# A change to a kernel

A Trainium2 kernel in raw Bass. Each change is traced through the code before it is run; then its result is given, and at the end why.

## The inputs

From the reference program:

~~~python
kernel_name = 'mk_lm_tower_d1_tok_ids1024_r4_4e2a29'
~~~

The reference program's inputs, by name, type and shape:

~~~text
x: int32 [4, 512]
L0_tok_weight: float32 [256, 50257]
L0_tok_bias: float32 [256]
L0_attn_x_r: float32 [1, 1, 256]
L0_attn_x_w: float32 [1, 1, 256]
L0_attn_x_k: float32 [1, 1, 256]
L0_attn_x_v: float32 [1, 1, 256]
L0_attn_x_a: float32 [1, 1, 256]
L0_attn_x_g: float32 [1, 1, 256]
L0_attn_w0: float32 [1, 1, 256]
L0_attn_w1: float32 [256, 64]
L0_attn_w2: float32 [64, 256]
L0_attn_a0: float32 [1, 1, 256]
L0_attn_a1: float32 [256, 64]
L0_attn_a2: float32 [64, 256]
L0_attn_v0: float32 [1, 1, 256]
L0_attn_v1: float32 [256, 32]
L0_attn_v2: float32 [32, 256]
L0_attn_g1: float32 [256, 128]
L0_attn_g2: float32 [128, 256]
L0_attn_k_k: float32 [1, 1, 256]
L0_attn_k_a: float32 [1, 1, 256]
L0_attn_r_k: float32 [4, 64]
L0_attn_Wr: float32 [256, 256]
L0_attn_Wk: float32 [256, 256]
L0_attn_Wv: float32 [256, 256]
L0_attn_Wo: float32 [256, 256]
L0_attn_ln_w: float32 [256]
L0_attn_ln_b: float32 [256]
L0_ffn_w_red: float32 [256, 16]
L0_ffn_wg: float32 [8, 16]
L0_ffn_W1: float32 [8, 256, 512]
L0_ffn_b1: float32 [8, 512]
L0_ffn_W2: float32 [8, 512, 256]
L0_ffn_b2: float32 [8, 256]
~~~

## The kernel

This version passes the check below. Parts that the changes do not touch are left out, as marked.

~~~python
import functools
from contextlib import ExitStack
import concourse.bass as bass
from concourse import mybir
F32 = mybir.dt.float32
U32 = mybir.dt.uint32
ALU = mybir.AluOpType
ACT = mybir.ActivationFunctionType
AX = mybir.AxisListType
B, T, C = 4, 512, 256
H, HS = 4, 64
L = 32
TILES = T // L
CH = 2
SLABS = TILES // CH
BLK = CH * B
NT = BLK * L
UN = CH * H
GR = 2 * H
SL = CH * L
E, HID, G = 8, 512, 16
HC = HID // 128
FT = 4
FN = FT * 128
WB, XB = 3, 6
ROUTE = """esum score scan_t more start tiles end base passed start2 place place2 place3 place_int slot_int slot base_no of_tile owner owner2 spare""".split()
SORTED = TILES + E - 1
DECAY = -0.6065306597126334
LIFT, LN2 = 20, 0.6931471805599453
LN_EPS, GN_EPS, KEY_LEAST = 1e-5, 0.00064, 1e-24
ORDER = """Q.X0:0 F.xn:2 P.norm:1 O.red:-1 R.T0:0 Q.T0:0 P.v:1 R.L0:0 Q.X1:0 P.lv:1 R.T1:0 Q.T1:0 P.lwa:1 R.L1:0 F.xT:2 O.yn:-1 N.st:-2
Q.X2:0 P.vga:1 R.T2:0 F.xx:2 Q.T2:0 R.L2:0 P.key:1 P.wup:1 Q.W0:0 O.zT:-1 P.lg:1 N.rs:-2 Q.X3:0 R.T3:0 P.cum:1 P.vc:1 N.lm:-2 P.decay:1 N.xn:-2
R.T6:-1 Q.T3:0 P.rt:1 R.L3:0 Q.A0:0 P.kP:1 P.ar:1 P.tokk:1 P.bP:1 Q.S0:0 R.T4:0 P.k:2 P.M:1 F.stats:3 F.rstd:3 P.q:1 O.out:-1 R.L6:-1 R.L4:0
Q.W1:0 P.g:1 O.add:-1 R.T5:0 Q.A1:0 P.tokb:1 P.masks:1 Q.S1:0 R.L5:0 O.sq:0 P.r:2 R.T7:-2 R.L7:-2 E.norm:0 E.turn:0 E.fold:0""".split()
EARLY = 2
MIXES = ["x_k", "x_r", "x_v", "x_w", "x_a", "x_g"]
HEADED = ["k_k", "k_a", "a0"]
CONSTS = [("ident", 128), ("ones_bd", 128), ("tri", B * SL), ("within", 2 * L), ("pairs", L), ("eye", L), ("low", 4 * L), ("iota", E),
          ("before", 128), ("tile_rows", TILES), ("tile_no", SORTED), ("slots", 128), ("row_no", TILES), ("spare_no", SORTED), ("mixes", 2 * len(MIXES)), ("headed", 2 * len(HEADED)), ("r_k_of", H),
          ("ln_rows", 2 * C)]
def routed(step):
    return ROUTE.index(step) + 1
def turns():
    steps = [(step[:step.index(":")], int(step[step.index(":") + 1:])) for step in ORDER]
    least, most = min(ahead for _, ahead in steps), max(ahead for _, ahead in steps)
    for turn in range(-most, SLABS - least):
        for step, ahead in steps:
            if 0 <= turn + ahead < SLABS:
                yield step, turn + ahead
def build(nc, table, tokens, tok_bias, consts, W, w1, w2, a1, a2, v1, v2, g1, g2, w_red, wg, W1, W2, b2, kept, out):
    ctx = ExitStack()
    with ctx:
        def sem(name):
            return ctx.enter_context(nc.semaphore(name))
        at = [0]
        WORDS = 52000
        arena = ctx.enter_context(nc.sbuf_tensor("arena", [128, WORDS], F32))
        def carve(*dims):
            n = 1
            for d in dims:
                n *= d
            flat = arena[:, at[0]:at[0] + n]
            at[0] += n
            assert at[0] <= WORDS, at[0]
            if len(dims) == 1:
                return flat
            names = "abcdef"[:len(dims)]
            return flat.rearrange(f"p ({' '.join(names)}) -> p {' '.join(names)}",
                                  **{k: d for k, d in zip(names[:-1], dims[:-1])})
# ... lines 70 to 77 left out
        less_k_a, less_mean, vmean, less_least, lifted_least = carve(2), carve(CH), carve(UN), carve(1), carve(1)
        ln_w, ln_b = cst["ln_rows"][:, 0:C], cst["ln_rows"][:, C:2 * C]
        stats = carve(CH, 6)
        stats2 = carve(TILES, 6)
        moments, moments2 = carve(CH, 2), carve(TILES, 2)
        stdev, rstd = carve(CH), carve(CH)
        stdev2, rstd2, less_mean2 = carve(TILES), carve(TILES), carve(TILES)
        eps_ln, eps_gn, lift = carve(1), carve(1), carve(1)
        ids = carve(TILES).bitcast(U32)
        zero_row = carve(C)
        ident = cst["ident"]
# ... lines 89 to 93 left out
        xn = carve(CH, C)
        xT = carve(2, CH + 1, B * L)
        xx = carve(2, NT).rearrange("p a (b t) -> p a b t", b=BLK)
# ... lines 97 to 99 left out
        invp, kP, bP = (carve(GR * SL) for _ in range(3))
        prod = [carve(2, B, SL + 1) for _ in range(2)]
        ar = [carve(2, CH, B, 2 * L) for _ in range(2)]
        state = carve(B, 2, HS)
        v, v2nd, vgate, sig_w, gate, rtv = (carve(CH, C) for _ in range(6))
        vsum, rt = carve(UN), carve(UN)
        vc, gw, qg = ([carve(CH, C) for _ in range(2)] for _ in range(3))
# ... lines 107 to 111 left out
        ysq, yn, z = carve(CH, C), carve(CH, C), carve(CH, C)
        yvar, yrs = carve(UN), carve(UN)
        zT = carve(2, NT)
# ... lines 115 to 142 left out
        ps = ctx.enter_context(nc.psum_tensor("ps", [128, 8, 512], F32))
# ... lines 144 to 154 left out
        block = ctx.enter_context(nc.Block())
        def after(engine, name, n, most=None):
            if n > 0:
                engine.wait_ge(s[name], n if most is None else min(n, most))
        def quarter(b):
            return slice(L * b, L * b + L)
        def half(e):
            return slice(HS * e, HS * e + HS)
        def by_group(x):
            return x.rearrange("p (g c t) -> p g c t", g=GR, c=CH)
        def pair(x, h2):
            return x[:, h2 * NT:(h2 + 1) * NT]
        def chunk(x, h2, c):
            return x[:, h2 * NT + c * 128:h2 * NT + (c + 1) * 128]
        def flat(x):
            return x.rearrange("p a b -> p (a b)")
        def per_unit(x):
            return x.rearrange("p c (h i) -> p (c h) i", h=H)
        @block.sync
        def _(sp):
            sp.dma_start(bias_rows, tok_bias[:, :]).then_inc(s["bias_in"], 16)
            sp.dma_start(all_consts, consts[:, :]).then_inc(s["consts_in"], 16)
            sp.dma_start(w_sb["k"], W[1]).then_inc(s["wk_in"], 16)
            sp.dma_start(w_sb["r"], W[0]).then_inc(s["wr_in"], 16)
            sp.dma_start(w_sb["v"], W[2]).then_inc(s["weights_in"], 16)
            for dst, src in ((v1_sb, v1), (w1_sb, w1), (a1_sb, a1), (g1_sb, g1)):
                sp.dma_start(dst, src[:, :, :]).then_inc(s["weights_in"], 16)
            for dst, src, rows in ((w2_sb, w2, 65), (a2_sb, a2, 128), (v2_sb, v2, 33), (g2_sb, g2, 128)):
                sp.dma_start(dst[0:rows, :], src[:, :]).then_inc(s["weights_in"], 16)
            sp.dma_start(w_sb["o"], W[3]).then_inc(s["weights_in"], 16)
            sp.wait_ge(s["zero_ok"], 1)
            sp.dma_start(kept[0:1, :].rearrange("r (w x) -> r w x", w=2), zero_row[0:1, :].unsqueeze(1).broadcast_to([1, 2, C])).then_inc(s["trash_in"], 16)
            sp.dma_start(wred_sb[0:G, :], w_red[:, :]).then_inc(s["ffn_in"], 16)
            sp.dma_start(wg_sb[0:E, :], wg[:, :]).then_inc(s["ffn_in"], 16)
            def keep(i):
                of = kept[1 + i * CH * 128:1 + (i + 1) * CH * 128, :].rearrange("(c p) (w x) -> p c w x", p=128, w=2)
                sp.wait_ge(s["slab_ok"], i + 1)
                sp.dma_start(of[:, :, 1, :], res[:, i * CH:(i + 1) * CH, :]).then_inc(s["res_kept"], 16)
                sp.wait_ge(s["xn2_ok"], i + 1)
                sp.dma_start(of[:, :, 0, :], xn2[:, i * CH:(i + 1) * CH, :] if i < SLABS - 1 else xn2_last).then_inc(s["xn2_kept"], 16)
            keep(0)
            for e in range(E):
                sp.dma_start(W2_sb[:, e * HC * C:(e + 1) * HC * C], W2[e]).then_inc(s["w2_in"], 16)
            sp.dma_start(b2_sb, b2[:, :]).then_inc(s["b2_in"], 16)
            for i in range(1, SLABS):
                keep(i)
            def load_w(q):
                if q >= WB:
                    sp.wait_ge(s["pre_ok"], q - WB + 1)
                e = sp.value_load(owner[0:1, q:q + 1], min_val=0, max_val=E - 1)
                sp.dma_start(W1_s[q % WB], W1[bass.ds(e, 1)].rearrange("e p x -> (e p) x")).then_inc(s[f"w1_in{q % WB}"], 16)
            sp.wait_ge(s["owner_u"], 1)
            for q in range(SORTED):
                load_w(q)
            for b in range(2):
                sp.wait_ge(s[f"o_out{b}"], 16 * ((SORTED + 1 - b) // 2))
        @block.gpsimd
        def _(pool):
            P = nc.gpsimd
            pool.dma_start(ids, tokens[:, :]).then_inc(s["ids_in"], 16)
            pool.wait_ge(s["ids_in"], 16)
            for t in range(TILES):
                pool.indirect_dma_start(out=res[:, t, :], out_offset=None, in_=table[:, :],
                                        in_offset=bass.IndirectOffsetOnAxis(ap=ids[:, t:t + 1], axis=0)
                                        ).then_inc(s[f"rows_in{t // CH}" if t < 2 * CH else "rows_in"], 16)
            pool.wait_ge(s["consts_in"], 16)
            pool.wait_ge(s["bias_in"], 16)
            def emit(step, i):
                n, par = i + 1, i % 2
                if step == "F.stats":
                    pool.wait_ge(s["biased"], n)
                    rows = res[:, i * CH:(i + 1) * CH, :]
                    P.tensor_tensor(rows, rows, bias_rows.unsqueeze(1).broadcast_to([128, CH, C]), ALU.add).then_inc(s["res_ok"], 1)
                elif step == "P.lv":
                    pool.wait_ge(s["v_ok"], n)
                    P.tensor_tensor(v2nd, v, v, ALU.subtract).then_inc(s["vd_ok"], 1)
                elif step == "P.vga":
                    pool.wait_ge(s["vg_ok"], n)
                    pool.wait_ge(s["vd_ok"], n)
                    P.tensor_tensor(v2nd, v2nd, vgate, ALU.mult).then_inc(s["vs_ok"], 1)
                    pool.wait_ge(s["vs_ok"], n)
                    P.tensor_tensor(v2nd, v2nd, v, ALU.add).then_inc(s["v2_ok"], 1)
                elif step == "P.g":
                    P.tensor_tensor(gw[par], gate, ln_w.unsqueeze(1).broadcast_to([128, CH, C]), ALU.mult)
                elif step == "P.vc":
                    pool.wait_ge(s["vmean_ok"], n)
                    P.tensor_tensor(per_unit(vc[par]), per_unit(v2nd), vmean.unsqueeze(2).broadcast_to([128, UN, HS]), ALU.subtract).then_inc(s["vc_ok"], 1)
                elif step == "P.q":
                    pool.wait_ge(s["rt_ok"], n)
                    P.tensor_tensor(per_unit(rtv), per_unit(v2nd), rt.unsqueeze(2).broadcast_to([128, UN, HS]), ALU.mult).then_inc(s["rtv_ok"], 1)
                    pool.wait_ge(s["rtv_ok"], n)
                    P.tensor_tensor(rtv, rtv, ln_b.unsqueeze(1).broadcast_to([128, CH, C]), ALU.add).then_inc(s["rtvb_ok"], 1)
                    pool.wait_ge(s["rtvb_ok"], n)
                    pool.wait_ge(s["g_ok"], n)
                    P.tensor_tensor(qg[par], rtv, gate, ALU.mult)
                elif step == "O.yn":
                    pool.wait_ge(s["yn_ok"], n)
                    P.tensor_tensor(yn, yn, gw[par], ALU.mult).then_inc(s["yg_ok"], 1)
                    pool.wait_ge(s["yg_ok"], n)
                    P.tensor_tensor(z, yn, qg[par], ALU.add).then_inc(s["z_ok"], 1)
            for step, i in turns():
                emit(step, i)
            def fetch(q):
                pool.indirect_dma_start(out=x_s[q % XB].rearrange("p w x -> p (w x)"), out_offset=None, in_=kept[:, :],
                                        in_offset=bass.IndirectOffsetOnAxis(ap=rows_u[:, q:q + 1], axis=0)
                                        ).then_inc(s[f"xs_in{q % XB}"], 16)
            pool.wait_ge(s["trash_in"], 16)
            pool.wait_ge(s["xn2_kept"], 16 * SLABS)
            pool.wait_ge(s["res_kept"], 16 * SLABS)
            pool.wait_ge(s["lists_ok"], 1)
            for q in range(XB):
                fetch(q)
            pool.wait_ge(s["lists_ok"], 3)
            for q in range(SORTED):
                pool.wait_ge(s["o2_ok"], q + 1)
                if q + XB < SORTED:
                    fetch(q + XB)
# ... lines 272 to 274 left out
        def _(act):
            A = nc.scalar
# ... lines 277 to 279 left out
            def emit(step, i):
                n, par = i + 1, i % 2
                if step == "F.rstd":
                    act.wait_ge(s["mom1_ok"], n)
                    A.activation(stdev[:, 0:CH], moments[:, 0:CH, 1], ACT.Ln, bias=eps_ln).then_inc(s["sd1_ok"], 1)
                    act.wait_ge(s["sd1_ok"], n)
                    A.activation(rstd[:, 0:CH], stdev[:, 0:CH], ACT.Exp, scale=-0.5).then_inc(s["rstd1_ok"], 1)
                elif step == "F.xn":
                    act.wait_ge(s["lessm_ok"], n)
# ... lines 289 to 291 left out
                elif step == "F.xT":
                    after(act, "mix_ok", 6 * i)
                    A.copy(xT[:, :, 0, :], xT[:, :, CH, :]).then_inc(s["xT_carry"], 1)
                    act.wait_ge(s["xT_carry"], n)
                    act.wait_ge(s["xT_ps"], n)
                    A.copy(xT[:, :, 1:CH + 1, :], ps[:, 0, :].rearrange("p (a c t) -> p a c t", a=2, c=CH)).then_inc(s["xT_ok"], 1)
                elif step == "P.k":
                    act.wait_ge(s["k_ps"], n)
# ... lines 300 to 309 left out
                elif step == "P.v":
                    A.preload_act_table_set("sigmoid_and_others")
                    act.wait_ge(s["v_ps"], n)
                    A.copy(flat(v), ps[:, 3, :]).then_inc(s["v_ok"], 1)
                elif step == "P.lv":
                    act.wait_ge(s["lv_ps"], n)
# ... lines 316 to 320 left out
                elif step == "P.vga":
# ... lines 322 to 328 left out
                    last.then_inc(s["t1_ok"], 1)
                    A.activation(flat(vgate), ps[:, 2, :], ACT.Sigmoid).then_inc(s["vg_ok"], 1)
                elif step == "P.wup":
                    act.wait_ge(s["wup_ps"], n)
                    A.activation(flat(sig_w), ps[:, 3, :], ACT.Sigmoid).then_inc(s["sig_ok"], 1)
                elif step == "P.lg":
                    act.wait_ge(s["lg_ps"], n)
                    A.activation(low_g, ps[:, 0, 0:NT], ACT.Sigmoid)
                    A.preload_act_table_set("natural_log_exp_and_others")
                elif step == "P.g":
                    act.wait_ge(s["g_ps"], n)
                    A.copy(flat(gate), ps[:, 0, :]).then_inc(s["g_ok"], 1)
                elif step == "P.decay":
                    act.wait_ge(s["cum_ps"], n)
                    for h2 in range(2):
                        last = A.activation(prod[par][:, h2, :, 1:SL + 1].rearrange("p b (c t) -> p c b t", c=CH),
                                            pair(ps[:, 2, :], h2).rearrange("p (c b t) -> p c b t", c=CH, b=B), ACT.Exp, scale=DECAY)
                    last
                    A.activation(invp, ps[:, 2, :], ACT.Exp, scale=-DECAY).then_inc(s["invp_ok"], 1)
                elif step == "P.norm":
                    act.wait_ge(s["nrm_ps"], n)
# ... lines 350 to 354 left out
                elif step == "P.rt":
                    act.wait_ge(s["rt_ps"], n)
                    after(act, "rtv_ok", i)
                    A.copy(rt, ps[:, 1, 0:UN]).then_inc(s["rt_ok"], 1)
                elif step == "P.tokk":
                    act.wait_ge(s["tokk_ps"], n)
# ... lines 361 to 413 left out
                elif step == "O.zT":
                    act.wait_ge(s["zT_ps"], n)
                    A.copy(flat(zT), ps[:, 7, :]).then_inc(s["zT_ok"], 1)
            for step, i in turns():
                emit(step, i)
# ... lines 419 to 421 left out
            def copy_x(q):
                b = q % 2
                act.wait_ge(s["xsT_ps"], q + 1)
                if q >= 2:
                    act.wait_ge(s["h_ps"], q - 1)
                nc.scalar.copy(x_sT[b], ps[:, b, 0:256].rearrange("p (a t) -> p a t", a=2)).then_inc(s["xsT_ok"], 1)
            def gelu_h(q):
                act.wait_ge(s["pre_ok"], q + 1)
                nc.scalar.activation(hT[q % 2], h_pre[q % 2], ACT.Gelu).then_inc(s["act_ok"], 1)
# ... lines 431 to 439 left out
        def _(dve):
            V = nc.vector
# ... lines 442 to 459 left out
            dve.wait_ge(s["consts_in"], 16)
            V.tensor_scalar(less_k_a, head_of["k_a"], -1.0, 1.0, ALU.mult, ALU.add).then_inc(s["zeroed"], 1)
            dve.wait_ge(s["bias_in"], 16)
            state_by = state.rearrange("p (b e) h i -> p e b (h i)", e=2)
            ps_state = ps[:, 6:8, 0:C].rearrange("p e (b x) -> p e b x", b=2)
            def mixed(j):
                for p in range(2):
                    last = V.scalar_tensor_tensor(out=mix[j % 3][:, p, :], in0=xx[:, p].rearrange("p b t -> p (b t)"),
                                                  scalar=mixed_by[MIXES[j]][:, p:p + 1],
                                                  in1=xT[:, p, 1:CH + 1, :].rearrange("p c t -> p (c t)"),
                                                  op0=ALU.mult, op1=ALU.add)
                return last
            def emit(step, i):
                n, par = i + 1, i % 2
                t_m, u_m = tu[par][:, 0], tu[par][:, 1]
                if step == "F.stats":
                    dve.wait_ge(*((s["rows_in"], 16 * (TILES - 2 * CH)) if i > 1 else (s[f"rows_in{i}"], 16 * CH)))
                    V.tensor_tensor(xn, res[:, i * CH:(i + 1) * CH, :], bias_rows.unsqueeze(1).broadcast_to([128, CH, C]), ALU.add).then_inc(s["biased"], 1)
                    dve.wait_ge(s["biased"], n)
                    for c in range(CH):
                        last = V.bn_stats(stats[:, c, :], xn[:, c, :])
                    last.then_inc(s["stats1_ok"], 1)
                    dve.wait_ge(s["stats1_ok"], n)
                    for c in range(CH):
                        last = V.bn_aggr(moments[:, c, :], stats[:, c, :])
                    last.then_inc(s["mom1_ok"], 1)
                elif step == "F.xn":
                    dve.wait_ge(s["rstd1_ok"], n)
                    V.scalar_tensor_tensor(out=less_mean, in0=moments[:, 0:CH, 0], scalar=-1.0, in1=rstd[:, 0:CH], op0=ALU.mult, op1=ALU.mult).then_inc(s["lessm_ok"], 1)
                elif step == "F.xx":
                    dve.wait_ge(s["xT_ok"], n)
                    xb = xT.rearrange("p a c (b t) -> p a (c b) t", t=L)
                    V.tensor_tensor(xx[:, :, :, 1:L], xb[:, :, B:B + BLK, 0:L - 1], xb[:, :, B:B + BLK, 1:L], ALU.subtract)
                    V.tensor_tensor(xx[:, :, :, 0:1], xb[:, :, 0:BLK, L - 1:L], xb[:, :, B:B + BLK, 0:1], ALU.subtract).then_inc(s["xx_ok"], 1)
                    dve.wait_ge(s["xx_ok"], n)
                    mixed(0).then_inc(s["mix_ok"], 1)
                    mixed(1).then_inc(s["mix_ok"], 1)
                elif step == "P.k":
                    mixed(2).then_inc(s["mix_ok"], 1)
                elif step == "P.r":
                    dve.wait_ge(s["k_ps"], n)
                    mixed(3).then_inc(s["mix_ok"], 1)
                elif step == "P.v":
                    dve.wait_ge(s["r_ps"], n)
                    mixed(4).then_inc(s["mix_ok"], 1)
                elif step == "P.lv":
                    dve.wait_ge(s["lv_ps"], n)
                    mixed(5).then_inc(s["mix_ok"], 1)
                elif step == "P.key":
                    V.tensor_tensor(kk, kk, inv, ALU.mult).then_inc(s["key_ok"], 1)
                    dve.wait_ge(s["t1_ok"], n)
                    V.tensor_tensor(k, k, t1, ALU.mult).then_inc(s["key_ok"], 1)
                    dve.wait_ge(s["key_ok"], 3 * i + 1)
                    V.scalar_tensor_tensor(out=bn, in0=kk, scalar=-1.0, in1=iclr, op0=ALU.mult, op1=ALU.mult).then_inc(s["key_ok"], 1)
                    dve.wait_ge(s["key_ok"], 3 * i + 2)
                    V.tensor_tensor(rk, r, k, ALU.mult).then_inc(s["rk_ok"], 1)
                elif step == "P.ar":
                    for part, src in enumerate((kk, r)):
                        for h2 in range(2):
                            upto = prod[par][:, h2, :, part:SL + part].rearrange("p b (c t) -> p c b t", c=CH)
                            last = V.tensor_tensor(ar[par][:, h2, :, :, part * L:(part + 1) * L], pair(src, h2).rearrange("p (c b t) -> p c b t", c=CH, b=B),
                                                   upto, ALU.mult)
                    last.then_inc(s["ar_ok"], 1)
                elif step == "P.kP":
                    dve.wait_ge(s["invp_ok"], n)
                    V.tensor_tensor(kP, k, invp, ALU.mult).then_inc(s["kP_ok"], 1)
                elif step == "P.bP":
                    V.tensor_tensor(bP, bn, invp, ALU.mult).then_inc(s["bP_ok"], 1)
                elif step == "P.vc":
                    dve.wait_ge(s["v2_ok"], n)
                    V.reduce_sum(vsum, per_unit(v2nd), axis=AX.X).then_inc(s["vsum_ok"], 1)
                    dve.wait_ge(s["vsum_ok"], n)
                    V.tensor_scalar(vmean, vsum, 1.0 / HS, None, ALU.mult).then_inc(s["vmean_ok"], 1)
                elif step == "P.masks":
                    dve.wait_ge(s["m_ps"], n)
                    within = cst["within"].unsqueeze(1).broadcast_to([128, UN, 2 * L])
                    t_0, u_0 = tu[par][:, 0], tu[par][:, 1]
                    V.tensor_tensor(n_b[par], ps[:, 2, :].rearrange("p (u x) -> p u x", u=UN), within, ALU.mult).then_inc(s["nb_ok"], 1)
                    dve.wait_ge(s["nb_ok"], n)
                    V.tensor_tensor(t_0, n_b[par][:, :, 0:L], cst["pairs"].unsqueeze(1).broadcast_to([128, UN, L]), ALU.mult).then_inc(s["t0_ok"], 1)
                    V.tensor_tensor(m_k[par], ps[:, 3, :].rearrange("p (u x) -> p u x", u=UN), within, ALU.mult)
                    dve.wait_ge(s["t0_ok"], 2 * i + 1)
                    V.tensor_tensor(t_0, t_0, cst["eye"].unsqueeze(1).broadcast_to([128, UN, L]), ALU.add).then_inc(s["t0_ok"], 1)
                    dve.wait_ge(s["t0_ok"], 2 * i + 2)
                    V.transpose(flat(u_0), flat(t_0)).then_inc(s["u_ok"], 1)
                elif step == "Q.X0":
                    dve.wait_ge(s["x_ps"], 4 * i + 1)
                    V.tensor_tensor(y_t, ps[:, 4, 0:UN * L].rearrange("p (u t) -> p u t", u=UN),
                                    cst["low"][:, 0 * L:1 * L].unsqueeze(1).broadcast_to([128, UN, L]), ALU.mult).then_inc(s["x_ok"], 1)
                elif step == "Q.T0":
                    dve.wait_ge(s["t_ps"], 4 * i + 1)
                    V.tensor_tensor(flat(t_m), ps[:, 6, 0:UN * L], flat(t_m), ALU.add).then_inc(s["t_ok"], 1)
                    dve.wait_ge(s["t_ok"], 4 * i + 1)
                    V.transpose(flat(u_m), flat(t_m)).then_inc(s["u_ok"], 1)
                elif step == "Q.X1":
                    dve.wait_ge(s["x_ps"], 4 * i + 2)
                    V.tensor_tensor(y_t, ps[:, 4, 0:UN * L].rearrange("p (u t) -> p u t", u=UN),
                                    cst["low"][:, 1 * L:2 * L].unsqueeze(1).broadcast_to([128, UN, L]), ALU.mult).then_inc(s["x_ok"], 1)
                elif step == "Q.T1":
                    dve.wait_ge(s["t_ps"], 4 * i + 2)
                    V.tensor_tensor(flat(t_m), ps[:, 6, 0:UN * L], flat(t_m), ALU.add).then_inc(s["t_ok"], 1)
                    dve.wait_ge(s["t_ok"], 4 * i + 2)
                    V.transpose(flat(u_m), flat(t_m)).then_inc(s["u_ok"], 1)
                elif step == "Q.X2":
                    dve.wait_ge(s["x_ps"], 4 * i + 3)
                    V.tensor_tensor(y_t, ps[:, 4, 0:UN * L].rearrange("p (u t) -> p u t", u=UN),
                                    cst["low"][:, 2 * L:3 * L].unsqueeze(1).broadcast_to([128, UN, L]), ALU.mult).then_inc(s["x_ok"], 1)
                elif step == "Q.T2":
                    dve.wait_ge(s["t_ps"], 4 * i + 3)
                    V.tensor_tensor(flat(t_m), ps[:, 6, 0:UN * L], flat(t_m), ALU.add).then_inc(s["t_ok"], 1)
                    dve.wait_ge(s["t_ok"], 4 * i + 3)
                    V.transpose(flat(u_m), flat(t_m)).then_inc(s["u_ok"], 1)
                elif step == "Q.X3":
                    dve.wait_ge(s["x_ps"], 4 * i + 4)
                    V.tensor_tensor(y_t, ps[:, 3, 0:UN * L].rearrange("p (u t) -> p u t", u=UN),
                                    cst["low"][:, 3 * L:4 * L].unsqueeze(1).broadcast_to([128, UN, L]), ALU.mult).then_inc(s["x_ok"], 1)
                elif step == "Q.T3":
                    dve.wait_ge(s["t_ps"], 4 * i + 4)
                    V.tensor_tensor(flat(t_m), ps[:, 6, 0:UN * L], flat(t_m), ALU.add).then_inc(s["t_ok"], 1)
                elif step == "Q.S0":
                    dve.wait_ge(s["s_ps"], 2 * i + 1)
                    V.tensor_tensor(state_by, ps_state, state_by, ALU.add).then_inc(s["s_ok0"], 1)
                elif step == "Q.S1":
                    dve.wait_ge(s["s_ps"], 2 * i + 2)
                    V.tensor_tensor(state_by, ps_state, state_by, ALU.add).then_inc(s["s_sum"], 1)
                    dve.wait_ge(s["s_sum"], n)
                    whole = prod[par][:, :, :, SL:SL + 1].rearrange("p h b x -> p b h x").broadcast_to([128, B, 2, HS])
                    V.tensor_tensor(state, state, whole, ALU.mult).then_inc(s["s_ok1"], 1)
                elif step == "O.red":
                    dve.wait_ge(s["ysq_ok"], n)
                    V.reduce_sum(yvar, per_unit(ysq), axis=AX.X).then_inc(s["yvar_ok"], 1)
                elif step == "O.yn":
                    dve.wait_ge(s["yrs_ok"], n)
                    V.scalar_tensor_tensor(out=per_unit(yn), in0=ps[:, 5, :].rearrange("p (u x) -> p u x", u=UN), scalar=1.0,
                                           in1=yrs.unsqueeze(2).broadcast_to([128, UN, HS]), op0=ALU.mult, op1=ALU.mult).then_inc(s["yn_ok"], 1)
                elif step == "O.add":
                    dve.wait_ge(s["res_ok"], n)
                    dve.wait_ge(s["o_ps"], n)
                    rows = res[:, i * CH:(i + 1) * CH, :].rearrange("p t c -> p (t c)")
                    V.tensor_tensor(rows, ps[:, 7, :], rows, ALU.add).then_inc(s["slab_ok"], 1)
                elif step == "N.st":
                    dve.wait_ge(s["slab_ok"], n)
# ... lines 602 to 666 left out
            V.scalar_tensor_tensor(out=start_t, in0=base_e.unsqueeze(2).broadcast_to([128, E, TILES]), scalar=128.0, in1=start_t,
                                   op0=ALU.mult, op1=ALU.add).then_inc(s["route"], 1)
            dve.wait_ge(s["route"], routed("start2"))
            V.tensor_tensor(place_e, ps[:, 4, 0:128].rearrange("p (t e) -> p t e", e=E), start_t.rearrange("p e t -> p t e"),
                            ALU.add).then_inc(s["route"], 1)
            dve.wait_ge(s["route"], routed("place"))
            V.tensor_tensor(place_e, place_e, onehot, ALU.mult).then_inc(s["route"], 1)
# ... lines 674 to 681 left out
            dve.wait_ge(s["route"], routed("slot"))
            V.tensor_tensor(first_f, place_f, slot_f, ALU.subtract).then_inc(s["route"], 1)
            dve.wait_ge(s["route"], routed("base_no"))
            V.scalar_tensor_tensor(out=of_tile, in0=cst["tile_no"].unsqueeze(1).broadcast_to([128, TILES, SORTED]), scalar=128.0,
                                   in1=first_f.unsqueeze(2).broadcast_to([128, TILES, SORTED]), op0=ALU.mult, op1=ALU.is_equal).then_inc(s["route"], 1)
            dve.wait_ge(s["route"], routed("of_tile"))
            V.tensor_tensor(wanted[:, :, 0, :], of_tile, cst["row_no"].unsqueeze(2).broadcast_to([128, TILES, SORTED]), ALU.mult)
            V.tensor_tensor(wanted[:, :, 1, :], of_tile, score.unsqueeze(2).broadcast_to([128, TILES, SORTED]), ALU.mult).then_inc(s["wanted_ok"], 1)
            for t in range(0, TILES, FT):
                V.tensor_tensor(at_slot[:, t:t + FT, :], cst["slots"].unsqueeze(1).broadcast_to([128, FT, 128]),
                                slot_f[:, t:t + FT].unsqueeze(2).broadcast_to([128, FT, 128]), ALU.is_equal).then_inc(s["slot_ok"], 1)
            V.reduce_sum(owner_f, passed, axis=AX.X).then_inc(s["route"], 1)
            dve.wait_ge(s["route"], routed("owner"))
            V.tensor_scalar(owner_f, owner_f, float(E - 1), None, ALU.min).then_inc(s["route"], 1)
            dve.wait_ge(s["route"], routed("owner2"))
            V.tensor_copy(owner, owner_f).then_inc(s["owner_u"], 1)
# ... lines 698 to 701 left out
            dve.wait_ge(s["route"], routed("spare"))
            V.tensor_tensor(out_u, ps[:, 5, 0:SORTED], spare_f, ALU.add).then_inc(s["lists_ok"], 1)
            def pre(q):
                b = q % 2
                dve.wait_ge(s["h_ps"], q + 1)
                V.tensor_tensor(h_pre[b], ps[:, 2 + b, :].rearrange("p (m t) -> p m t", m=HC),
                                W1_s[q % WB][:, 2 * HID:2 * HID + HC].unsqueeze(2).broadcast_to([128, HC, 128]), ALU.add).then_inc(s["pre_ok"], 1)
            def result(q):
                b = q % 2
                e = dve.value_load(owner[0:1, q:q + 1], min_val=0, max_val=E - 1)
                dve.wait_ge(s["o2_ps"], q + 1)
                V.tensor_tensor(o_b[b], ps[:, 6 + b, 0:C], b2_sb[:, bass.ds(e * C, C)], ALU.add).then_inc(s["ob_ok"], 1)
                dve.wait_ge(s["ob_ok"], q + 1)
                if q >= 2:
                    dve.wait_ge(s[f"o_out{b}"], 16 * (q // 2))
                V.scalar_tensor_tensor(out=o_s[b], in0=o_b[b], scalar=row_score[:, q:q + 1], in1=x_s[q % XB][:, 1, :], op0=ALU.mult,
                                       op1=ALU.add).then_inc(s["o2_ok"], 1)
            dve.wait_ge(s["b2_in"], 16)
            dve.wait_ge(s["lists_ok"], 2)
# ... lines 721 to 726 left out
        def _(pe):
# ... lines 728 to 732 left out
            def headed(w, src, bank):
                for h2 in range(2):
                    for kt in range(2):
                        last = mul(pair(ps[:, bank, :], h2), w[:, kt, h2 * 128:(h2 + 1) * 128], src[:, kt, :], start=kt == 0, stop=kt == 1)
                return last
            def by_token(w, src, bank):
                for c in range(CH):
                    for kt in range(2):
                        last = mul(ps[:, bank, c * C:(c + 1) * C], src[:, kt, c * 128:(c + 1) * 128], w[:, kt, :], start=kt == 0, stop=kt == 1)
                return last
            def up_by_token(w, src, bank, rows):
                for c in range(CH):
                    last = mul(ps[:, bank, c * C:(c + 1) * C], src[0:rows, c * 128:(c + 1) * 128], w[0:rows, :], start=True, stop=True)
                return last
            def to_tokens(src, bank):
                for c in range(CH):
                    for h2 in range(2):
                        last = nc.tensor.transpose(ps[:, bank, c * C + h2 * 128:c * C + (h2 + 1) * 128], chunk(src, h2, c), ident)
                return last
            def emit(step, i):
                n, par = i + 1, i % 2
                t_m, u_m = tu[par][:, 0], tu[par][:, 1]
                if step == "F.xT":
                    pe.wait_ge(s["xn_ok"], n)
                    after(pe, "lv_ok", i)
                    for p in range(2):
                        for c in range(CH):
                            last = nc.tensor.transpose(ps[:, 0, p * NT + c * 128:p * NT + (c + 1) * 128], xn[:, c, p * 128:(p + 1) * 128], ident)
                    last.then_inc(s["xT_ps"], 1)
                elif step == "P.k":
                    if i == 0:
                        pe.wait_ge(s["wk_in"], 16)
                    pe.wait_ge(s["mix_ok"], 6 * i + 1)
                    after(pe, "rt_ok", i)
                    headed(w_sb["k"], mix[0], 1).then_inc(s["k_ps"], 1)
                elif step == "P.r":
                    if i == 0:
                        pe.wait_ge(s["wr_in"], 16)
                    pe.wait_ge(s["mix_ok"], 6 * i + 2)
                    after(pe, "nb_ok", i)
                    headed(w_sb["r"], mix[1], 2).then_inc(s["r_ps"], 1)
                elif step == "P.v":
                    if i == 0:
                        pe.wait_ge(s["weights_in"], 16 * 10)
                    pe.wait_ge(s["mix_ok"], 6 * i + 3)
                    by_token(w_sb["v"], mix[2], 3).then_inc(s["v_ps"], 1)
                elif step == "P.lv":
                    if i == EARLY + 2:
                        pe.wait_ge(s["wl_ok"], 1)
                    for kt in range(2):
                        last = mul(ps[0:32, 0, 0:NT], v1_sb[:, kt, :], mix[2][:, kt, :], start=kt == 0, stop=kt == 1)
                    last.then_inc(s["lv_ps"], 1)
                elif step == "P.lwa":
                    pe.wait_ge(s["mix_ok"], 6 * i + 5)
                    pe.wait_ge(s["nmax_ok"], n)
                    for kt in range(2):
                        mul(ps[0:64, 1, 0:NT], w1_sb[:, kt, :], mix[0][:, kt, :], start=kt == 0, stop=kt == 1)
                        last = mul(ps[64:128, 1, 0:NT], a1_sb[:, kt, :], mix[1][:, kt, :], start=kt == 0, stop=kt == 1)
                    last.then_inc(s["lwa_ps"], 1)
                elif step == "P.vga":
                    pe.wait_ge(s["la_ok"], n)
                    for c in range(CH):
                        mul(ps[:, 2, c * C:(c + 1) * C], low_v[0:33, c * 128:(c + 1) * 128], v2_sb[0:33, :], start=True, stop=True)
                        last = mul(pair(ps[:, 1, :], c), a2_sb[64:128, c * 128:(c + 1) * 128], low_a[64:128, :], start=True, stop=True)
                    last.then_inc(s["vga_ps"], 1)
                elif step == "P.wup":
                    up_by_token(w2_sb, low_w, 3, 65).then_inc(s["wup_ps"], 1)
                elif step == "P.lg":
                    after(pe, "xT_ok", i + 2, 1 * SLABS)
                    for kt in range(2):
                        last = mul(ps[:, 0, 0:NT], g1_sb[:, kt, :], mix[2][:, kt, :], start=kt == 0, stop=kt == 1)
                    last.then_inc(s["lg_ps"], 1)
                elif step == "P.g":
                    pe.wait_ge(s["tokk_ok"], n)
                    up_by_token(g2_sb, low_g, 0, 128).then_inc(s["g_ps"], 1)
                elif step == "P.cum":
                    pe.wait_ge(s["sig_ok"], n)
                    for h2 in range(2):
# ... lines 811 to 816 left out
                    mul(ps[:, 1, :], cst["ones_bd"], ksq, start=True, stop=True).then_inc(s["nrm_ps"], 1)
                elif step == "P.rt":
                    pe.wait_ge(s["rk_ok"], n)
                    for c in range(CH):
                        for h2 in range(2):
                            last = mul(ps[:, 1, c * H + 2 * h2:c * H + 2 * h2 + 2], chunk(rk, h2, c), r_k_of[:, 2 * h2:2 * h2 + 2], start=True, stop=True)
                    last.then_inc(s["rt_ps"], 1)
                elif step == "P.tokk":
                    pe.wait_ge(s["kP_ok"], n)
                    to_tokens(kP, 0).then_inc(s["tokk_ps"], 1)
                elif step == "P.tokb":
                    after(pe, "kk_ok", i + 2, 1 * SLABS)
                    to_tokens(bP, 1).then_inc(s["tokb_ps"], 1)
                elif step == "P.M":
                    pe.wait_ge(s["bP_ok"], n)
                    for hp in range(2):
                        for part, (src, bank) in enumerate(((bP, 2), (kP, 3))):
                            if hp:
                                pe.wait_ge(s["m_half"], 2 * i + part + 1)
                            for c in range(CH):
                                for h in (hp, hp + 2):
                                    for b in range(B):
                                        u = c * H + h
                                        last = mul(ps[quarter(b), bank, u * 2 * L:(u + 1) * 2 * L], chunk(src, h // 2, c)[half(hp), quarter(b)],
                                                   ar[par][half(hp), h // 2, c, b, :], start=True, stop=True)
# ... lines 842 to 901 left out
                elif step == "Q.W0":
                    pe.wait_ge(s["vc_ok"], n)
                    for part, bank, at in ((0, 4, 0), (L, 5, 0 * C)):
                        for h in range(H):
# ... lines 906 to 1093 left out
            def up_x(q):
                b = q % 2
                pe.wait_ge(s[f"xs_in{q % XB}"], 16 * (q // XB + 1))
                if q >= 2:
                    pe.wait_ge(s["xsT_ok"], q - 1)
                for p in range(2):
                    last = nc.tensor.transpose(ps[:, b, p * 128:(p + 1) * 128], x_s[q % XB][:, 0, p * 128:(p + 1) * 128], ident)
                last.then_inc(s["xsT_ps"], 1)
            def up_h(q):
                b = q % 2
                pe.wait_ge(s[f"w1_in{q % WB}"], 16 * (q // WB + 1))
                pe.wait_ge(s["xsT_ok"], q + 1)
                if q >= 2:
                    pe.wait_ge(s["pre_ok"], q - 1)
                for m in range(HC):
                    for p in range(2):
                        last = mm(ps[:, 2 + b, m * 128:(m + 1) * 128], W1_s[q % WB][:, p * HID + m * 128:p * HID + (m + 1) * 128], x_sT[b][:, p, :],
                                  start=p == 0, stop=p == 1)
                last.then_inc(s["h_ps"], 1)
            def down_h(q, e):
                b = q % 2
                pe.wait_ge(s["act_ok"], q + 1)
                if q >= 2:
                    pe.wait_ge(s["ob_ok"], q - 1)
                for m in range(HC):
                    last = mm(ps[:, 6 + b, 0:C], hT[b][:, m, :], W2_sb[:, bass.ds(e * (HC * C) + m * C, C)], start=m == 0, stop=m == HC - 1)
                last.then_inc(s["o2_ps"], 1)
# ... lines 1121 to 1131 left out
def kernel(**inputs):
# ... lines 1133 to 1136 left out
    P = "L0_attn_"
    def two(w):
        return np.ascontiguousarray(w.reshape(2, 128, -1).transpose(1, 0, 2))
# ... lines 1140 to 1185 left out
    args = [nc.dram_tensor(name, value.shape, mybir.dt.from_np(value.dtype), kind="ExternalInput").ap()
            for name, value in arrays.items()]
    args.append(nc.dram_tensor("kept", (TILES * 128 + 1, 2 * C), F32, kind="Internal").ap())
    args.append(nc.dram_tensor("out", ((TILES + SORTED) * 128 + 1, C), F32, kind="ExternalOutput").ap())
# ... lines 1190 to 1193 left out
~~~

## The check

Each version is built for the chip and then run in the instruction-level simulator with its race detector on. The run must end, and the outputs must be finite and agree with the reference within bounds. A version can fail by a data race, a semaphore race, a deadlock, NaN or inf, wrong values, a read of memory that it has not written, or a refusal by the build. The simulator fills memory that was never written with NaN and refuses most reads of bytes that still belong to an earlier tile.

## Change 1, to the kernel above

~~~diff
--- before.py
+++ after.py
@@ -32,6 +32,12 @@
 Q.X2:0 P.vga:1 R.T2:0 F.xx:2 Q.T2:0 R.L2:0 P.key:1 P.wup:1 Q.W0:0 O.zT:-1 P.lg:1 N.rs:-2 Q.X3:0 R.T3:0 P.cum:1 P.vc:1 N.lm:-2 P.decay:1 N.xn:-2
 R.T6:-1 Q.T3:0 P.rt:1 R.L3:0 Q.A0:0 P.kP:1 P.ar:1 P.tokk:1 P.bP:1 Q.S0:0 R.T4:0 P.k:2 P.M:1 F.stats:3 F.rstd:3 P.q:1 O.out:-1 R.L6:-1 R.L4:0
 Q.W1:0 P.g:1 O.add:-1 R.T5:0 Q.A1:0 P.tokb:1 P.masks:1 Q.S1:0 R.L5:0 O.sq:0 P.r:2 R.T7:-2 R.L7:-2 E.norm:0 E.turn:0 E.fold:0""".split()
+FIRST = """P.norm:1 P.v:1 P.lv:1 P.lwa:1 P.vga:1 P.key:1 P.wup:1 P.lg:1 P.cum:1 P.decay:1 F.xn:2 P.kP:1 P.ar:1 P.bP:1 F.xT:2 P.vc:1 P.rt:1 P.tokk:1 F.xx:2 P.M:1 P.q:1
+P.k:2 P.tokb:1 P.masks:1 F.stats:3 F.rstd:3 P.g:1 P.r:2""".split()
+LAST = """Q.X0:0 F.xn:2 P.norm:1 O.red:-1 R.T0:0 Q.T0:0 P.v:1 R.L0:0 Q.X1:0 P.lv:1 R.T1:0 Q.T1:0 P.lwa:1 R.L1:0 F.xT:2 O.yn:-1 N.st:-2
+Q.X2:0 P.vga:1 R.T2:0 F.xx:2 Q.T2:0 R.L2:0 P.key:1 P.wup:1 Q.W0:0 O.zT:-1 P.lg:1 N.rs:-2 Q.X3:0 R.T3:0 P.cum:1 P.vc:1 N.lm:-2 P.decay:1 N.xn:-2
+R.T6:-1 Q.T3:0 P.rt:1 R.L3:0 Q.A0:0 P.kP:1 P.ar:1 P.tokk:1 P.bP:1 Q.S0:0 R.T4:0 P.k:2 P.M:1 F.stats:3 F.rstd:3 P.q:1 O.out:-1 R.L6:-1 R.L4:0
+Q.W1:0 P.g:1 O.add:-1 R.T5:0 Q.A1:0 P.tokb:1 P.masks:1 Q.S1:0 R.L5:0 O.sq:0 P.r:2 R.T7:-2 R.L7:-2 E.norm:0 E.turn:0 E.fold:0""".split()
 EARLY = 2
 MIXES = ["x_k", "x_r", "x_v", "x_w", "x_a", "x_g"]
 HEADED = ["k_k", "k_a", "a0"]
@@ -41,12 +47,12 @@
 def routed(step):
     return ROUTE.index(step) + 1
 def turns():
-    steps = [(step[:step.index(":")], int(step[step.index(":") + 1:])) for step in ORDER]
-    least, most = min(ahead for _, ahead in steps), max(ahead for _, ahead in steps)
-    for turn in range(-most, SLABS - least):
-        for step, ahead in steps:
-            if 0 <= turn + ahead < SLABS:
-                yield step, turn + ahead
+    first, middle, last = ([(step[:step.index(":")], int(step[step.index(":") + 1:])) for step in order] for order in (FIRST, ORDER, LAST))
+    ahead = [n for _, n in first + middle + last]
+    for turn in range(-max(ahead), SLABS - min(ahead)):
+        for step, n in first if turn < 0 else middle if turn < SLABS - 1 else last:
+            if 0 <= turn + n < SLABS:
+                yield step, turn + n
 def build(nc, table, tokens, tok_bias, consts, W, w1, w2, a1, a2, v1, v2, g1, g2, w_red, wg, W1, W2, b2, kept, out):
     ctx = ExitStack()
     with ctx:
@@ -172,6 +178,7 @@
             return x.rearrange("p c (h i) -> p (c h) i", h=H)
         @block.sync
         def _(sp):
+            sp.dma_start(ids, tokens[:, :]).then_inc(s["ids_in"], 16)
             sp.dma_start(bias_rows, tok_bias[:, :]).then_inc(s["bias_in"], 16)
             sp.dma_start(all_consts, consts[:, :]).then_inc(s["consts_in"], 16)
             sp.dma_start(w_sb["k"], W[1]).then_inc(s["wk_in"], 16)
@@ -211,7 +218,6 @@
         @block.gpsimd
         def _(pool):
             P = nc.gpsimd
-            pool.dma_start(ids, tokens[:, :]).then_inc(s["ids_in"], 16)
             pool.wait_ge(s["ids_in"], 16)
             for t in range(TILES):
                 pool.indirect_dma_start(out=res[:, t, :], out_offset=None, in_=table[:, :],
@@ -228,7 +234,7 @@
                 elif step == "P.lv":
                     pool.wait_ge(s["v_ok"], n)
                     P.tensor_tensor(v2nd, v, v, ALU.subtract).then_inc(s["vd_ok"], 1)
-                elif step == "P.vga":
+                elif step == "P.vga" and i > 0:
                     pool.wait_ge(s["vg_ok"], n)
                     pool.wait_ge(s["vd_ok"], n)
                     P.tensor_tensor(v2nd, v2nd, vgate, ALU.mult).then_inc(s["vs_ok"], 1)
@@ -236,7 +242,7 @@
                     P.tensor_tensor(v2nd, v2nd, v, ALU.add).then_inc(s["v2_ok"], 1)
                 elif step == "P.g":
                     P.tensor_tensor(gw[par], gate, ln_w.unsqueeze(1).broadcast_to([128, CH, C]), ALU.mult)
-                elif step == "P.vc":
+                elif step == "P.vc" and i > 0:
                     pool.wait_ge(s["vmean_ok"], n)
                     P.tensor_tensor(per_unit(vc[par]), per_unit(v2nd), vmean.unsqueeze(2).broadcast_to([128, UN, HS]), ALU.subtract).then_inc(s["vc_ok"], 1)
                 elif step == "P.q":
@@ -526,10 +532,19 @@
                 elif step == "P.bP":
                     V.tensor_tensor(bP, bn, invp, ALU.mult).then_inc(s["bP_ok"], 1)
                 elif step == "P.vc":
+                    if i == 0:
+                        dve.wait_ge(s["vg_ok"], 1)
+                        dve.wait_ge(s["vd_ok"], 1)
+                        V.tensor_tensor(v2nd, v2nd, vgate, ALU.mult).then_inc(s["vs_ok"], 1)
+                        dve.wait_ge(s["vs_ok"], 1)
+                        V.tensor_tensor(v2nd, v2nd, v, ALU.add).then_inc(s["v2_ok"], 1)
                     dve.wait_ge(s["v2_ok"], n)
                     V.reduce_sum(vsum, per_unit(v2nd), axis=AX.X).then_inc(s["vsum_ok"], 1)
                     dve.wait_ge(s["vsum_ok"], n)
                     V.tensor_scalar(vmean, vsum, 1.0 / HS, None, ALU.mult).then_inc(s["vmean_ok"], 1)
+                    if i == 0:
+                        dve.wait_ge(s["vmean_ok"], 1)
+                        V.tensor_tensor(per_unit(vc[par]), per_unit(v2nd), vmean.unsqueeze(2).broadcast_to([128, UN, HS]), ALU.subtract).then_inc(s["vc_ok"], 1)
                 elif step == "P.masks":
                     dve.wait_ge(s["m_ps"], n)
                     within = cst["within"].unsqueeze(1).broadcast_to([128, UN, 2 * L])
@@ -744,6 +759,9 @@
                 for c in range(CH):
                     last = mul(ps[:, bank, c * C:(c + 1) * C], src[0:rows, c * 128:(c + 1) * 128], w[0:rows, :], start=True, stop=True)
                 return last
+            def fill(count):
+                for _ in range(2 * count):
+                    mul(ps[:, 6, 0:128], ident, ident, start=True, stop=True)
             def to_tokens(src, bank):
                 for c in range(CH):
                     for h2 in range(2):
@@ -753,6 +771,14 @@
                 n, par = i + 1, i % 2
                 t_m, u_m = tu[par][:, 0], tu[par][:, 1]
                 if step == "F.xT":
+                    if i == 0:
+                        fill(10)
+                        pe.wait_ge(s["biased"], 1)
+                        fill(1)
+                        pe.wait_ge(s["mom1_ok"], 1)
+                        fill(1)
+                        pe.wait_ge(s["rstd1_ok"], 1)
+                        fill(1)
                     pe.wait_ge(s["xn_ok"], n)
                     after(pe, "lv_ok", i)
                     for p in range(2):
~~~

### Trace

**Step 1. The diff in its order.**
- New lists `FIRST` and `LAST`, beside `ORDER`.
- `turns()` uses `FIRST` for `turn < 0`, `ORDER` for turns 0 to `SLABS - 2`, `LAST` afterwards. Pool, ACT, DVE and PE all walk this one generator.
- The load of `ids` moves from the Pool queue to the SP queue; semaphore `ids_in`.
- Pool skips `P.vga` and `P.vc` for slab 0 (`v2nd`, `vc[0]`; `vs_ok`, `v2_ok`, `vc_ok`).
- DVE does that work inside `P.vc` when `i == 0`.
- PE gains `fill`, matmuls of `ident` into bank 6, columns 0 to 127.
- PE `F.xT` for slab 0 gains fills and waits on `biased`, `mom1_ok`, `rstd1_ok`.

**Step 2. The range of turns.** `TILES` = 512/32 = 16, so `SLABS` = 8. The offsets run from -2 to 3, so turns run from -3 to 9, as before. For a negative turn only steps with an offset of 1 or more can give a valid slab. `ORDER` has 28 such steps, and `FIRST` lists 28: P.norm, P.v, P.lv, P.lwa, P.vga, P.key, P.wup, P.lg, P.cum, P.decay, F.xn, P.kP, P.ar, P.bP, F.xT, P.vc, P.rt, P.tokk, F.xx, P.M, P.q, P.k, P.tokb, P.masks, F.stats, F.rstd, P.g, P.r. None is missing or doubled. `LAST` reads word for word like `ORDER`. So only turns -3, -2 and -1 change their order.

**Step 3. The `ids` load.** The Pool still has `pool.wait_ge(s["ids_in"], 16)` before the first gather, and a DMA's full count of 16 means that all its data landed, as the Trainium skill's DMA page states. One DMA raises `ids_in`. The move is ordered by that wait.

**Step 4. Slab 0 on the DVE.** Pool `P.lv` writes `v2nd` and raises `vd_ok`. The DVE waits `vg_ok` 1 and `vd_ok` 1, multiplies, waits `vs_ok` 1, adds `v`, then waits `v2_ok` 1 before `reduce_sum`. The subtraction into `vc[0]` follows `dve.wait_ge(s["vmean_ok"], 1)`. Each same-engine read after write has its semaphore. Does a second engine racing on `vs_ok` matter? Pool's slab 1 increments are in turn 0. Before its `P.vga` there, Pool has to pass `P.q` of slab 0, which waits `rt_ok`, `rtv_ok` and `g_ok`. Its `P.lv` of slab 1 waits `v_ok` 2. For `v2nd` itself, Pool `P.q` of slab 0 reads it by `per_unit(v2nd)`. PE `P.rt` waits `rk_ok`, which does not by itself prove that the DVE's `v2_ok` was reached. On the DVE, `P.key` raises `rk_ok` before `P.vc` starts, so the Pool could read `v2nd` in `P.q` with only `rt_ok` behind it. In the old code Pool's own wait on `v2_ok` was not needed, because Pool passed `vmean_ok` in `P.vc`; that wait is now skipped for slab 0. What else could order it? `g_ok` comes after the first instruction of `P.q`, so it does not help. `P.rt` is after `P.vc` in `FIRST`, but PE and ACT have no printed wait in `P.rt` on the DVE's `P.vc`. On PE, `P.rt` follows `F.xT` of slab 1, which waits `xn_ok` 2; the DVE's `F.xn` feeds that and precedes `P.vc`. So a race is a real possibility here, provided the run gets this far.

**Step 5. The fills.** `ident` is a const, loaded under `consts_in`. Whether PE waits for it before `fill(10)` would stand in lines 728 to 732, which are left out. The later waits are fed by DVE and ACT: `biased` 1 and `mom1_ok` 1 come from `F.stats` in turn -3, `rstd1_ok` 1 from ACT's `F.rstd` in turn -3, and PE reaches `F.xT` of slab 0 in turn -2. None of these producers needs PE first. Bank 6 is next written by PE itself in turn 0; nothing reads the fills. These do not cycle.

**Step 6. Turn -2 on PE.** Slab 0 does `F.xT`, then `P.k` and `P.r`. `xT_ps` reaches 1. ACT copies, and `xT_ok` reaches 1. DVE `F.xx` waits `xT_ok` 1 and raises `mix_ok` to 2, then 3 at `P.k` and 4 at `P.r`. `P.k` waits `mix_ok` 1, `P.r` waits 2. All are met.

**Step 7. Turn -1 on PE, looking for waits that reach ahead.** Two PE steps wait for the next slab: `P.lg` and `P.tokb`. `P.tokb` of slab 0 has `after(pe, "kk_ok", i + 2, 1 * SLABS)`, so `kk_ok` 2, which by its name and use belongs to `P.k` of slab 1; `FIRST` puts `P.k:2` before `P.tokb:1`, as `ORDER` does. For `P.lg` the line is `after(pe, "xT_ok", i + 2, 1 * SLABS)`. With i = 0 it is `wait_ge(xT_ok, min(2, 8))`, that is 2. Who brings `xT_ok` to 2? The printed increment is ACT's `A.copy(xT[:, :, 1:CH + 1, :], ...).then_inc(s["xT_ok"], 1)`, one per slab. F.xx's `dve.wait_ge(s["xT_ok"], n)` agrees with that count. The slab 1 copy follows `act.wait_ge(s["xT_ps"], 2)`, and `xT_ps` 2 is raised by PE's transposes in `F.xT` with i = 1.

**Step 8. Where PE issues those transposes.** `F.xT:2` with slab 1 falls in turn -1. In `ORDER` it precedes `P.lg:1` (`P.lwa:1 R.L1:0 F.xT:2 ... P.lg:1`), so the old wait was satisfiable. In `FIRST` the sequence is `P.lg:1 P.cum:1 P.decay:1 F.xn:2 P.kP:1 P.ar:1 P.bP:1 F.xT:2`. PE therefore stops at `P.lg` of slab 0 for a count that only its own later `F.xT` of slab 1 can lead to. A wait on PE's stream holds all that follows, so the transposes are never issued. No diff line alters the `P.lg` wait.

**Step 9. Does another engine rescue it?** ACT at `P.lg` waits `lg_ps` 1, which PE has not raised, so ACT stops there too, before `F.xn` of slab 1. The DVE passes `P.key` and stops at `P.kP`, waiting `invp_ok`. Pool reaches `P.q` of slab 0 and waits `rt_ok`. Nobody raises `xT_ok`. The cycle holds on every schedule, and the possible race of Step 4 lies beyond it, since `P.rt` is never issued.

**Step 10. Weighing.** The stop in turn -1 is certain: PE waits for `xT_ok` 2 in `P.lg` before issuing the transposes for it. The unordered `v2nd` read is only possible and is not reached. The unseen `consts_in` wait for the fills is the one thing that could be met earlier. The forecast is a deadlock.

Verdict before the run: it deadlocks (chance of passing: 3 in 100).

### Result

The version failed with a data race.

~~~text
RaceCondition: Single-core race (core 0)
READ(arena) without proper synchronization with prior op WRITE(arena) which is Activation instruction #16, but this READ is only synchronized with Activation instructions through #10.
Prior Instruction I-886 : ACT Activation wait:S[lnk_ok]>=1 out=[dt.float32@arena_set+17041:[[52000, 128], [1, 512]]] in=[dt.float32@arena_set+17041:[[52000, 128], [1, 512]], dt.float32@arena_set+5952:[[52000, 128], [1, 1]], -0.5, 0] func=ActivationFunctionType.Exp 
Current Instruction I-1731 : DVE TensorTensor out=[dt.float32@arena_set+15505:[[52000, 128], [1, 512]]] in=[dt.float32@arena_set+15505:[[52000, 128], [1, 512]], dt.float32@arena_set+17041:[[52000, 128], [1, 512]]] op=AluOpType.mult  update:S[key_ok]++1
~~~

## Trying a fix

The DVE multiply at arena 15505 by 17041 opens `P.key` (`kk`, `inv`). ACT's Exp writes `inv` as Activation #16; the DVE has seen ACT only through #10. `ORDER` puts `F.xx:2`, with its `xT_ok` wait, between `P.norm:1` and `P.key:1`; `FIRST` puts it after. The existing `t1_ok` wait must precede the multiply: ACT raises it in `P.vga`, after `P.norm`. `FIRST` loses three more orders. `P.lg` waits `xT_ok` 2 before `F.xT` of slab 1 (Steps 7 to 9); that wait also covers `mix[2]`, so the steps must move. Pool's `P.q` lacks `v2_ok` for slab 0 (Step 4). `P.g` now follows `P.tokb`, so the next `P.lv` likely overwrites bank 0 without knowing that `gate` was copied; it needs `g_ok`.

~~~diff
--- before.py
+++ after.py
@@ -33,5 +33,5 @@
 R.T6:-1 Q.T3:0 P.rt:1 R.L3:0 Q.A0:0 P.kP:1 P.ar:1 P.tokk:1 P.bP:1 Q.S0:0 R.T4:0 P.k:2 P.M:1 F.stats:3 F.rstd:3 P.q:1 O.out:-1 R.L6:-1 R.L4:0
 Q.W1:0 P.g:1 O.add:-1 R.T5:0 Q.A1:0 P.tokb:1 P.masks:1 Q.S1:0 R.L5:0 O.sq:0 P.r:2 R.T7:-2 R.L7:-2 E.norm:0 E.turn:0 E.fold:0""".split()
-FIRST = """P.norm:1 P.v:1 P.lv:1 P.lwa:1 P.vga:1 P.key:1 P.wup:1 P.lg:1 P.cum:1 P.decay:1 F.xn:2 P.kP:1 P.ar:1 P.bP:1 F.xT:2 P.vc:1 P.rt:1 P.tokk:1 F.xx:2 P.M:1 P.q:1
+FIRST = """P.norm:1 P.v:1 P.lv:1 P.lwa:1 P.vga:1 P.key:1 P.wup:1 F.xn:2 F.xT:2 P.lg:1 P.cum:1 P.decay:1 P.kP:1 P.ar:1 P.bP:1 P.vc:1 P.rt:1 P.tokk:1 F.xx:2 P.M:1 P.q:1
 P.k:2 P.tokb:1 P.masks:1 F.stats:3 F.rstd:3 P.g:1 P.r:2""".split()
 LAST = """Q.X0:0 F.xn:2 P.norm:1 O.red:-1 R.T0:0 Q.T0:0 P.v:1 R.L0:0 Q.X1:0 P.lv:1 R.T1:0 Q.T1:0 P.lwa:1 R.L1:0 F.xT:2 O.yn:-1 N.st:-2
@@ -247,4 +247,5 @@
                     P.tensor_tensor(per_unit(vc[par]), per_unit(v2nd), vmean.unsqueeze(2).broadcast_to([128, UN, HS]), ALU.subtract).then_inc(s["vc_ok"], 1)
                 elif step == "P.q":
+                    pool.wait_ge(s["v2_ok"], n)
                     pool.wait_ge(s["rt_ok"], n)
                     P.tensor_tensor(per_unit(rtv), per_unit(v2nd), rt.unsqueeze(2).broadcast_to([128, UN, HS]), ALU.mult).then_inc(s["rtv_ok"], 1)
@@ -513,6 +514,6 @@
                     mixed(5).then_inc(s["mix_ok"], 1)
                 elif step == "P.key":
+                    dve.wait_ge(s["t1_ok"], n)
                     V.tensor_tensor(kk, kk, inv, ALU.mult).then_inc(s["key_ok"], 1)
-                    dve.wait_ge(s["t1_ok"], n)
                     V.tensor_tensor(k, k, t1, ALU.mult).then_inc(s["key_ok"], 1)
                     dve.wait_ge(s["key_ok"], 3 * i + 1)
@@ -806,4 +807,5 @@
                     if i == EARLY + 2:
                         pe.wait_ge(s["wl_ok"], 1)
+                    after(pe, "g_ok", i)
                     for kt in range(2):
                         last = mul(ps[0:32, 0, 0:NT], v1_sb[:, kt, :], mix[2][:, kt, :], start=kt == 0, stop=kt == 1)
~~~

ACT raises `t1_ok` after writing `inv`, so the first multiply is ordered. `F.xn:2 F.xT:2` before `P.lg:1` lets `xT_ok` reach 2: its `lv_ok` and `mix_ok` needs are met by earlier steps. The waits on `v2_ok` and `g_ok` add no cycle, since both counts come from earlier steps. No increment count changes. The remaining risk is another order that `FIRST` loses in left-out lines, for example around `P.tokb` or `P.M`. Chance of passing: 66 in 100.

The patched version passed the check.

The run confirms that the four hunks together pass; none was tested alone, and the patched version was not run on a chip. The earlier `t1_ok` wait cures the reported race. "so the steps must move" is too strong: by the printed lines `P.lg` could wait for `mix_ok` 6, `P.tokk` for `xT_ok` 2 and `P.bP` for `key_ok` 3. The move gives up the change's place for `F.xn:2` and `F.xT:2`. The `v2nd` order is not one that `FIRST` loses: it goes with Pool's skipped `P.vc` for slab 0, which held the `vmean_ok` wait. The `g_ok` wait rests on left-out lines and may be surplus. That ACT's Exp into `inv` stands in `P.norm` is also inferred, since the body of that step is left out.

## Why change 1 failed

An engine's wait covers another engine's earlier writes only from its own place in program order. ACT runs as a strict FIFO, as the Trainium skill's TensorE page states, so any later increment on an ACT compute instruction would cover `inv`. Before the change the `xT_ok` wait in `F.xx:2` did so by its position. The overview page calls unsynchronised access a real hazard: a chip could read an unfinished `inv` (not run).

The trace in hindsight. Step 2 names three turns where only turn -1 changes its order, and it stops short. It found that "only turns -3, -2 and -1 change their order", yet apart from Step 4's look at `v2nd` the trace used the new order only to see whether waits are met or reach ahead. No step asked which reads had relied on waits at the old positions. Step 9 even says "The DVE passes `P.key`" without asking what orders `inv` there. Step 10 is false where it calls the unseen `consts_in` wait "the one thing that could be met earlier": the race is met before the cycle, so the forecast of a deadlock missed it.

The cycle of Steps 7 to 9 stands on the printed lines, though no run shows it. The race comes first because the first multiply of `P.key` needs only `lv_ps`, which PE raises before `P.lg`. The patched version lacks the cycle, since `F.xT:2` now precedes `P.lg:1`.

The `v2nd` race of Step 4 was likewise not shown by a run. The patched version has `pool.wait_ge(s["v2_ok"], n)` before that read, so it lacks this race too.

To carry over. When a change reorders the steps that several engines walk, list each read and each overwrite without a wait of its own, find the wait in an earlier step that covered it, and check that this wait still comes first. Do this as well as looking for cycles.
